# A change to a kernel

A Trainium2 kernel in Tile for eight cores. Each change is traced through the code before it is run; then its result is given, and at the end why.

## The inputs

From the reference program:

~~~python
kernel_name = 'mk_adj_preln_d4_adj_r2_abf3d5'
~~~

The reference program's inputs, by name, type and shape, before any split over the cores:

~~~text
x: bfloat16 [3327, 256]
adj: bfloat16 [3327, 3327]
L1_gnn_W_sa: bfloat16 [256, 256]
L1_gnn_a_sa: bfloat16 [1, 512]
L1_gnn_W_gcnb: bfloat16 [256, 256]
L1_gnn_b_gcnb: bfloat16 [256]
L1_gnn_Wa: bfloat16 [1, 512]
L1_gnn_ba: bfloat16 [1]
L1_gnn_Wb: bfloat16 [1, 512]
L1_gnn_bb: bfloat16 [1]
L2_gnn_Wq: bfloat16 [256, 256]
L2_gnn_bq: bfloat16 [256]
L2_gnn_Wk: bfloat16 [256, 256]
L2_gnn_bk: bfloat16 [256]
L2_gnn_Wv: bfloat16 [256, 256]
L2_gnn_bv: bfloat16 [256]
L3_gnn_W_stack: bfloat16 [2, 256, 512]
~~~

## The kernel

This version passes the check below. Lines that stand in the diff are not repeated here, as marked.

~~~python
from contextlib import contextmanager
import concourse.bass as bass
from concourse import mybir
F32 = mybir.dt.float32
BF = mybir.dt.bfloat16
ACT = mybir.ActivationFunctionType
ALU = mybir.AluOpType
AX = mybir.AxisListType
N = 3327
D = 256
OWN = 416
# ... lines 12 to 17 stand in the diff
class K:
    def __init__(self, tc, ins, out):
        self.tc, self.nc, self.ins, self.out = tc, tc.nc, ins, out
    def jts(self, c):
# ... lines 22 to 27 stand in the diff
        nc, sb, ins = self.nc, self.const, self.ins
        iota_r = sb.tile([128, 128], F32, name="iota_r")
        iota_c = sb.tile([128, 1], F32, name="iota_c")
        nc.gpsimd.iota(iota_r[:], [[1, 128]], base=0, channel_multiplier=0, allow_small_or_imprecise_dtypes=True)
        nc.gpsimd.iota(iota_c[:], [[0, 1]], base=0, channel_multiplier=1, allow_small_or_imprecise_dtypes=True)
        self.ident = sb.tile([128, 128], BF, name="ident")
# ... lines 34 to 39 stand in the diff
    def load_rows(self):
        nc, ins = self.nc, self.ins
        eng = nc.sync
        pid = eng.partition_id()
        r0 = eng.snap(pid * OWN)
        last = eng.snap((pid * 2911 + 2911) // 7)
        self.x16, self.adjr = [], []
        for t in range(4):
            x = self.const.tile([128, D], BF, name=f"x16_{t}")
            self.x16.append(x)
        for t in range(4):
            n = TW[t] if t < 3 else 31
            eng.dma_start(out=self.x16[t][:n, :], in_=ins["x"][bass.ds(r0 + t * 128, n), :])
        eng.dma_start(out=self.x16[3][31:32, :], in_=ins["x"][bass.ds(last, 1), :])
# ... lines 54 to 60 stand in the diff
            self.adjr.append(a)
    def load_weights(self):
        nc, sb, ins = self.nc, self.const, self.ins
        q = nc.scalar
        def nat(name, ap, pool=None):
            w = (pool or sb).tile([128, 2, ap.shape[1]], BF, name=name)
            q.dma_start(out=w[:], in_=ap.rearrange("(k p) e -> p k e", p=128))
            return w
        def rowb(name, ap1):
            n = ap1.shape[0]
            t = sb.tile([128, n], BF, name=name)
            q.dma_start(out=t[:], in_=ap1.rearrange("(o n) -> o n", o=1).partition_broadcast(128) if False else ap1.unsqueeze(0).broadcast_to([128, n]))
            return t
        def col(name, ap1):
            t = sb.tile([128, 2], BF, name=name)
            q.dma_start(out=t[:], in_=ap1.rearrange("(k p) -> p k", p=128))
            return t
        self.Wsa = nat("Wsa", ins["L1_gnn_W_sa"][:, :])
        self.Wg = sb.tile([128, 2, 258], BF, name="Wg")
        q.dma_start(out=self.Wg[:, :, :256], in_=ins["L1_gnn_W_gcnb"][:, :].rearrange("(k p) e -> p k e", p=128))
        wa, wb = ins["L1_gnn_Wa"][0, :], ins["L1_gnn_Wb"][0, :]
        self.au = col("au", ins["L1_gnn_a_sa"][0, 0:256])
        self.av = col("av", ins["L1_gnn_a_sa"][0, 256:512])
        ca1, cb1 = col("ca1", wa[0:256]), col("cb1", wb[0:256])
        self.ca2, self.cb2 = col("ca2", wa[256:512]), col("cb2", wb[256:512])
        self.bab = sb.tile([128, 2], BF, name="bab")
        q.dma_start(out=self.bab[:, 0:1], in_=ins["L1_gnn_ba"][:].unsqueeze(0).broadcast_to([128, 1]))
        q.dma_start(out=self.bab[:, 1:2], in_=ins["L1_gnn_bb"][:].unsqueeze(0).broadcast_to([128, 1]))
        self.bg = rowb("bg", ins["L1_gnn_b_gcnb"][:])
        self.bv = rowb("bv", ins["L2_gnn_bv"][:])
        self.bqc = col("bqc", ins["L2_gnn_bq"][:])
        Wq = nat("P", ins["L2_gnn_Wq"][:, :], self.Pp)
        self.Wk = nat("Wk", ins["L2_gnn_Wk"][:, :])
        Wv = nat("P", ins["L2_gnn_Wv"][:, :], self.Pp)
        self.W1, W2 = [], []
        for l in range(2):
            w = nat(f"W3_{l}", ins["L3_gnn_W_stack"][l, :, :])
            self.W1.append(w)
            W2.append(w)
        nc.gpsimd.tensor_copy(self.Wg[:, :, 256], ca1[:])
        nc.gpsimd.tensor_copy(self.Wg[:, :, 257], cb1[:])
        self.bqf = sb.tile([128, 2], F32, name="bqf")
# ... lines 103 to 109 stand in the diff
                    nc.tensor.transpose(pv[:, ke, kd * 128:(kd + 1) * 128],
                                        src[:, kd, off + ke * 128:off + ke * 128 + 128], self.ident[:])
            nc.vector.tensor_copy(o[:], pv)
            return o
        WsaT = tr("WsaT", self.Wsa, 0)
        self.WqT = tr("WqT", Wq, 0)
        self.WvT = tr("WvT", Wv, 0)
        self.W2T = [tr(f"W2T_{l}", W2[l], 256) for l in range(2)]
        ps = self.ms()
        av = sb.tile([128, 2, 2], BF, name="avlr")
        nc.gpsimd.tensor_copy(av[:, :, 0], self.au[:])
        nc.gpsimd.tensor_copy(av[:, :, 1], self.av[:])
        for kd in range(2):
            for ke in range(2):
                nc.tensor.matmul(ps[:, kd * 2:kd * 2 + 2], WsaT[:, ke, kd * 128:(kd + 1) * 128], av[:, ke, :],
                                 start=ke == 0, stop=ke == 1)
        wf = sb.tile([128, 2, 2], F32, name="wf")
        nc.vector.tensor_copy(wf[:], ps[:, 0:4].rearrange("p (k c) -> p k c", k=2))
        self.wv = sb.tile([128, 2, 6], BF, name="wv")
        lo = sb.tile([128, 2, 2], F32, name="wlo")
        for c, s in ((0, 1), (2, 0)):
            nc.vector.tensor_copy(self.wv[:, :, c], wf[:, :, s])
            nc.vector.tensor_tensor(lo[:, :, s], wf[:, :, s], self.wv[:, :, c], ALU.subtract)
            nc.vector.tensor_copy(self.wv[:, :, c + 1], lo[:, :, s])
        nc.vector.tensor_copy(self.wv[:, :, 4], self.ca2[:])
        nc.vector.tensor_copy(self.wv[:, :, 5], self.cb2[:])
        self.wlr = sb.tile([128, 2, 2, 128], BF, name="wlr")
        for k in range(2):
            for c in range(2):
                nc.vector.tensor_copy(self.wlr[:, k, c, :], self.wv[:, k, 2 + c:3 + c].broadcast_to([128, 128]))
    def ln(self, x, out, n):
        nc, w = self.nc, self.work
        st = w.tile([128, 6], F32, name="lnst")
        mv = w.tile([128, 2], F32, name="lnmv")
        nc.vector.bn_stats(st[:n], x)
        nc.vector.bn_aggr(mv[:n], st[:n])
        ve = w.tile([128, 1], F32, name="lnve")
# ... lines 147 to 155 stand in the diff
        hTg = [self.gat.tile([128, 8, 2 * TW[c]], BF, name=f"hTg_{c}") for c in range(4)] if with_T else []
        outs = [g[:] for g in hg + hTg]
        with self.tc.collective(replica_groups=[list(range(8))], shared_outs=outs, sems=len(outs)) as cc:
            self.cc, self.nhg, self.nhTg = cc, hg, hTg
            yield
        self.hg, self.hTg = hg, hTg
    def send(self, t, h, hT=None):
        cc = self.cc
        if hT is not None:
            inc = cc.remote_dma_broadcast_einops(self.nhTg[t][:], hT, remote_sem=cc.sems[4 + t], repeat="R d f -> S d R f")
            cc.wait_inc(cc.sems[4 + t], inc, acquire=[self.nhTg[t][:]])
        pat = dict(repeat="R p f -> S p R f") if t < 3 else dict(repeat="R (q p) f -> S (R p) q f", sizes={"p": 16})
        inc = cc.remote_dma_broadcast_einops(self.nhg[t][:], h, remote_sem=cc.sems[t], **pat)
        cc.wait_inc(cc.sems[t], inc, acquire=[self.nhg[t][:]])
    def transpose_own(self, src, n, name):
        nc = self.nc
        ps = self.msb()
        o = self.keep.tile([128, 2, n], BF, name=name, bufs=2 if name.startswith("hT") else 1)
        pv = ps[:, :2 * n].rearrange("p (k i) -> p k i", k=2)
        for k in range(2):
            nc.tensor.transpose(pv[:, k, :], src[:n, k * 128:(k + 1) * 128], self.ident[:n, :n])
        nc.vector.tensor_copy(o[:], pv)
        return o
    def jslice(self, jt):
        c = jt // 8
        return self.hg[c][:, jt - c * 8, :]
    def layer0(self):
        nc, w, tc = self.nc, self.work, self.tc
        with self.exchange(HW, False):
            for t in range(4):
                n = TW[t]
                h = w.tile([128, HW], BF, name=f"h0_{t}", bufs=1)
                nc.vector.memset(h[:, 256:260], 1.0)
                self.ln(self.x16[t][:n, :], h[:n, :256], n)
                self.send(t, h[:n, :])
        self.adjT = self.const.tile([128, NJ, OWN], BF, name="adjT")
        self.maskT = self.big.tile([128, NJ, OWN], BF, name="maskT")
        self.tailc = []
        self.x1 = []
        for t in range(4):
            n = TW[t]
            tcol = self.const.tile([128, 2, 8, 16], BF, name=f"tailc_{t}")
            self.tailc.append(tcol)
            av = self.adjr[t][:n, :].rearrange("i (r x) -> i r x", r=8)
            nc.gpsimd.tensor_copy(tcol[:n], av[:, :, 384:416].rearrange("i r (q p) -> i q r p", q=2))
            for c in range(4):
                jts = self.jts(c)
                ps = self.psT.tile([128, 8, 128], BF, name="pt")
                for ji, jt in enumerate(jts):
                    src = av[:, ji, c * 128:(c + 1) * 128] if c < 3 else tcol[:n, ji, :, :].rearrange("i r p -> i (r p)")
                    nc.tensor.transpose(ps[:, ji, :n], src, self.ident[:n, :n])
                dst = self.adjT[:, jts[0]:jts[-1] + 1, t * 128:t * 128 + n]
                if c % 2 == 0:
                    nc.scalar.copy(dst, ps[:, :len(jts), :n])
# ... lines 210 to 236 stand in the diff
            nc.vector.scalar_tensor_tensor(x1[:n], tm[:n, :256], rd[:n, 0:1], self.x16[t][:n, :], ALU.mult, ALU.add)
            self.x1.append(x1)
            self.publish1(t)
    def publish1(self, t):
        nc, w = self.nc, self.work
        n = TW[t]
        if t == 0:
            self.SLb = self.big.tile([128, OWN], F32, name="SLb")
            self.sm = []
        h = w.tile([128, HW], BF, name=f"h1_{t}", bufs=1)
        nc.vector.memset(h[:, 256:258], 1.0)
        self.ln(self.x1[t][:n], h[:n, :256], n)
        hT = self.transpose_own(h, n, f"hT_{t}")
        ps = self.ms()
        for k in range(2):
            nc.tensor.matmul(ps[:n, 0:6], hT[:, k, :], self.wv[:, k, :], start=k == 0, stop=k == 1)
        s = self.keep.tile([128, 6], F32, name=f"sm_{t}")
        nc.vector.tensor_copy(s[:n], ps[:n, 0:6])
        nc.vector.tensor_tensor(s[:n, 0:1], s[:n, 0:1], s[:n, 1:2], ALU.add)
        nc.vector.tensor_copy(h[:n, 258:259], s[:n, 0:1])
        nc.vector.tensor_tensor(h[:n, 259:260], s[:n, 0:1], h[:n, 258:259], ALU.subtract)
        self.send(t, h[:n, :])
        self.sm.append(s)
        ps = self.ms()
        i = 0
        for k in range(2):
            for c in range(2):
                nc.tensor.matmul(ps[:, :n], self.wlr[:, k, c, :], hT[:, k, :], start=i == 0, stop=i == 3)
                i += 1
        nc.scalar.copy(self.SLb[:, t * 128:t * 128 + n], ps[:, :n])
    def layer1(self):
        nc, w = self.nc, self.work
        SLb, sm = self.SLb, self.sm
        eT = self.maskT
        for c in range(4):
            jts = self.jts(c)
            nj = len(jts)
            sr = w.tile([128, 8], F32, name="sr")
            nc.vector.tensor_tensor(sr[:, :nj], self.hg[c][:, :, 258], self.hg[c][:, :, 259], ALU.add)
# ... lines 276 to 304 stand in the diff
            z2 = w.tile([128, 2], F32, name="z2")
            nc.vector.tensor_tensor(z2[:n], pb[:n, 256:258], sm[t][:n, 4:6], ALU.add)
            nc.vector.tensor_tensor(z2[:n], z2[:n], self.bab[:n], ALU.add)
            a = self.keep.tile([128, 2], F32, name=f"att_{t}")
            nc.scalar.activation(z2[:n], z2[:n], ACT.Tanh, scale=0.5)
            nc.vector.tensor_scalar(a[:n], z2[:n], 0.5, 0.5, ALU.mult, ALU.add)
            g = self.keep.tile([128, 256], F32, name=f"gb_{t}")
            nc.vector.tensor_tensor(g[:n], pb[:n, :256], self.bg[:n], ALU.add)
            nc.vector.tensor_scalar(g[:n], g[:n], a[:n, 1:2], None, ALU.mult)
            at.append(a)
            gb.append(g)
            x1h = self.x1[t]
            nc.gpsimd.tensor_scalar(x1h[:n], x1h[:n], 1.0, 0.5, ALU.mult, ALU.add)
        self.x2 = []
        self.at, self.gb = at, gb
        with self.exchange(D, True):
            self.layer1_rows()
    def layer1_rows(self):
        nc, w = self.nc, self.work
# ... lines 324 to 333 stand in the diff
            nc.scalar.activation(sl[:n], sl[:n], ACT.Exp)
            rden = w.tile([128, 1], F32, name="rden")
            nc.vector.scalar_tensor_tensor(rden[:n], sl[:n], 1e-5, pe[:n, 256:257], ALU.mult, ALU.add)
            nc.vector.reciprocal(rden[:n], rden[:n])
            nc.vector.tensor_tensor(rden[:n], rden[:n], at[t][:n, 0:1], ALU.mult)
            xi = w.tile([128, 256], BF, name="xi")
            nc.scalar.activation(xi[:n], pe[:n, :256], ACT.Copy, scale=rden[:n, 0:1])
            xiT = self.transpose_own(xi, n, f"tsT_{t}")
# ... lines 342 to 348 stand in the diff
            nc.vector.scalar_tensor_tensor(x2[:n], pre[:n], 0.5, self.x1[t][:n], ALU.mult, ALU.add)
            self.x2.append(x2)
            self.publish_att(t, x2, "a", self.WqT, self.Wk, self.bqf, 1.0 / 16.0)
            nc.gpsimd.tensor_tensor(x2[:n], x2[:n], self.bv[:n], ALU.add)
    def publish_att(self, t, x, tag, Wa, Wb, bias, scale):
        n = TW[t]
        if t == 0:
            self.h, self.qp = [], []
        if tag is not None:
            h = self.keep.tile([128, D], BF, name=f"h{tag}_{t}")
            self.ln(x[:n], h[:n, :], n)
        else:
            h = x
        hT = self.transpose_own(h, n, f"hT_{t}")
        self.send(t, h[:n, :], hT[:].rearrange("p k i -> p (k i)"))
        self.h.append(h)
        self.qp.append(self.q_two(t, hT, Wa, Wb, bias, scale))
# ... lines 366 to 429 stand in the diff
            self.nc.tensor.matmul(py[:n, :256], OT[:, k, :n], W[:, k, 0:256], start=k == 0, stop=k == 1)
        return py
    def q_two(self, t, hT, Wa, Wb, bias, scale):
        nc, w = self.nc, self.work
        n = TW[t]
        p1 = self.ms()
        q = w.tile([128, 2, 128], BF, name="q1")
        for e in range(2):
            for k in range(2):
                nc.tensor.matmul(p1[:, e * 128:e * 128 + n], Wa[:, k, e * 128:(e + 1) * 128], hT[:, k, :],
                                 start=k == 0, stop=k == 1)
        for e in range(2):
            if bias is None:
                nc.scalar.copy(q[:, e, :n], p1[:, e * 128:e * 128 + n])
            else:
                nc.scalar.activation(q[:, e, :n], p1[:, e * 128:e * 128 + n], ACT.Identity, bias=bias[:, e:e + 1])
        p2 = self.ms()
        qp = self.keep.tile([128, 2, n], BF, name=f"qp_{t}", bufs=2)
        for e in range(2):
            for k in range(2):
                nc.tensor.matmul(p2[:, e * 128:e * 128 + n], Wb[:, k, e * 128:(e + 1) * 128], q[:, k, :n],
                                 start=k == 0, stop=k == 1)
        nc.vector.tensor_scalar(qp[:], p2[:, :256].rearrange("p (k i) -> p k i", k=2)[:, :, :n], scale, None, ALU.mult)
        return qp
    def layer2(self):
        nc, w = self.nc, self.work
        self.x3 = []
        def finish(t, OT, rinv):
            n = TW[t]
            py = self.proj(OT, n, self.WvT)
            x3 = self.keep.tile([128, D], F32, name=f"xa_{t}")
            nc.vector.scalar_tensor_tensor(x3[:n], py[:n, :256], rinv[:n, 0:1], self.x2[t][:n], ALU.mult, ALU.add)
            self.x3.append(x3)
            self.publish_att(t, x3, "b", self.W1[0], self.W2T[0], None, 1.0)
        with self.exchange(D, True):
            self.attention("add", finish)
    def layer3(self):
        nc, w = self.nc, self.work
        hb = self.h
# ... lines 469 to 475 stand in the diff
            self.publish_att(t, o, None, self.W1[1], self.W2T[1], None, 1.0)
        with self.exchange(D, True):
            self.attention("mul", finish_a)
        hx = self.h
        gl = [self.gat.tile([128, 8, D], BF, name=f"hg_{t}") if t < 3 else self.gat.tile([128, 8, D], BF, name="hTg_0") for t in range(4)]
# ... lines 481 to 487 stand in the diff
            nc.vector.tensor_tensor(o[:n], y[:n], self.x3[t][:n], ALU.add)
            cc = self.cc
            inc = cc.remote_dma_broadcast_einops(gl[t][:n], o[:n, :], remote_sem=cc.sems[t], repeat="R p f -> S p R f")
            cc.wait_inc(cc.sems[t], inc, acquire=[gl[t][:n]])
            out = self.out
            eng = nc.sync
            m = n if t < 3 else 31
            eng.dma_start(out=out[0:7 * OWN, :].rearrange("(r x) d -> x r d", r=7)[t * 128:t * 128 + n], in_=gl[t][:n, 0:7, :])
            eng.dma_start(out=out[7 * OWN + t * 128:7 * OWN + t * 128 + m, :], in_=gl[t][:m, 7, :])
        with self.tc.collective(replica_groups=[list(range(8))], shared_outs=[g[:] for g in gl], sems=4) as self.cc:
            self.attention("mul", finish_b)
    def run(self):
        tc = self.tc
# ... lines 501 to 508 stand in the diff
            self.layer0()
            self.layer1()
            self.layer2()
            self.layer3()
def kernel(tc, ins, outs):
    K(tc, ins, outs[0]).run()
~~~

## The check

Each version is built for the chip and then run in the instruction-level simulator with its race detector on. The run must end, and the outputs must be finite and agree with the reference within bounds. A version can fail by a data race, a semaphore race, a deadlock, NaN or inf, wrong values, a read of memory that it has not written, or a refusal by the build. The simulator fills memory that was never written with NaN and refuses most reads of bytes that still belong to an earlier tile. Tile gives a tile its slot at its first write; tiles of one tag take their slots in the order in which the code first writes them, while other ready work may be reordered; a deadlock over slots is found when the kernel is built.

## Change 1, to the kernel above

~~~diff
--- before.py
+++ after.py
@@ -12,6 +12,8 @@
 TW = [128, 128, 128, 32]
 NJ = 26
 EPS = 1e-5
+GT = [[0, 1, 2, 3, 4, 5, 6], [8, 9, 10, 11, 12, 13, 14], [16, 17, 18, 19, 20, 21, 22], [7, 15, 23, 24, 25]]
+SC = [(i * 512, 512) for i in range(6)] + [(3072, 255)]
 HW = 260
 def input_shard_spec():
     return {}
@@ -22,6 +24,8 @@
         return range(c * 8, c * 8 + 8) if c < 3 else range(24, 26)
     def ms(self):
         return self.psM.tile([128, 512], F32, name="m")
+    def ss(self):
+        return self.psS.tile([128, 512], F32, name="s")
     def msb(self):
         return self.psM.tile([128, 1024], BF, name="m")
     def setup(self):
@@ -34,6 +38,14 @@
         nc.vector.tensor_scalar(self.ident[:], iota_r[:], iota_c[:, 0:1], None, ALU.is_equal)
         self.ident2 = sb.tile([128, 128], BF, name="ident2")
         nc.vector.tensor_scalar(self.ident2[:], iota_r[:], iota_c[:, 0:1], 2.0, ALU.is_equal, ALU.mult)
+        self.identF = sb.tile([128, 128], F32, name="identF")
+        nc.vector.tensor_scalar(self.identF[:], iota_r[:], iota_c[:, 0:1], None, ALU.is_equal)
+        self.G = sb.tile([128, 32], F32, name="G")
+        nc.vector.tensor_reduce(self.G[:], self.identF[:].rearrange("p (g i) -> p i g", g=4), AX.X, ALU.add)
+        self.Gb = sb.tile([128, 32], BF, name="Gb")
+        nc.vector.tensor_copy(self.Gb[:], self.G[:])
+        self.one = sb.tile([1, 1], F32, name="one")
+        nc.vector.memset(self.one[:], 1.0)
         self.pw = sb.tile([128, 2], F32, name="pw")
         nc.vector.memset(self.pw[:, 0:1], -0.5)
         nc.vector.memset(self.pw[:, 1:2], 0.5)
@@ -54,7 +66,10 @@
         for t in range(4):
             n = TW[t] if t < 3 else 31
             a = self.const.tile([128, N + 1], BF, name=f"adjr_{t}")
-            nc.vector.memset(a[:TW[t], N:N + 1], 0.0)
+            if t < 3:
+                nc.vector.memset(a[:, N:N + 1], 0.0)
+            else:
+                nc.gpsimd.memset(a[:], 0.0)
             eng.dma_start(out=a[:n, :N], in_=ins["adj"][bass.ds(r0 + t * 128, n), :])
             if t == 3:
                 eng.dma_start(out=a[31:32, :N], in_=ins["adj"][bass.ds(last, 1), :])
@@ -103,7 +118,7 @@
         nc.gpsimd.tensor_copy(self.bqf[:], self.bqc[:])
         def tr(name, src, off):
             ps = self.msb()
-            o = sb.tile([128, 2, 256], BF, name=name)
+            o = self.work.tile([128, 2, 256], BF, name="PT", bufs=2) if name == "WsaT" else sb.tile([128, 2, 256], BF, name=name)
             pv = ps[:, :512].rearrange("p (e d) -> p e d", e=2)
             for ke in range(2):
                 for kd in range(2):
@@ -147,9 +162,9 @@
         nc.vector.tensor_scalar(ve[:n], mv[:n, 1:2], EPS, None, ALU.add)
         rs = w.tile([128, 1], F32, name="lnrs")
         nc.gpsimd.tensor_tensor(rs[:n], ve[:n], self.pw[:n, 0:1], ALU.pow)
-        nm = w.tile([128, 1], F32, name="lnnm")
-        nc.vector.tensor_scalar(nm[:n], mv[:n, 0:1], rs[:n, 0:1], -1.0, ALU.mult, ALU.mult)
-        nc.scalar.activation(out, x, ACT.Relu, bias=nm[:n, 0:1], scale=rs[:n, 0:1])
+        xm = w.tile([128, D], F32, name="tm")
+        nc.vector.tensor_scalar(xm[:n], x, mv[:n, 0:1], 0.0, ALU.subtract, ALU.max)
+        nc.vector.tensor_scalar(out, xm[:n], rs[:n, 0:1], None, ALU.mult)
     @contextmanager
     def exchange(self, width, with_T):
         hg = [self.gat.tile([128, len(self.jts(c)), width], BF, name=f"hg_{c}") for c in range(4)]
@@ -210,27 +225,56 @@
                 else:
                     nc.vector.tensor_copy(dst, ps[:, :len(jts), :n])
                 nc.vector.tensor_scalar(self.maskT[:, jts[0]:jts[-1] + 1, t * 128:t * 128 + n], dst, 0.0, None, ALU.is_gt)
+        self.adjTt = self.const.tile([128, 7, 4, 32], BF, name="adjTt")
+        nc.gpsimd.memset(self.adjTt[:], 0.0)
+        for g in range(4):
+            for u, jt in enumerate(GT[g]):
+                nc.gpsimd.tensor_copy(self.adjTt[:, u, g, :], self.adjT[:, jt, 384:416])
         with self.exchange(HW, False):
             self.layer0_rows()
+    def fold(self, dst_ps, parts, cols):
+        for p, o in zip(parts, dst_ps):
+            self.nc.tensor.matmul(o[:32, :cols], self.G[:], p[:, :cols], start=True, stop=True)
+    def tail_mm(self, m, width):
+        nc = self.nc
+        ps = self.ss()
+        for jt in range(NJ):
+            g = jt % 4
+            nc.tensor.matmul(ps[32 * g:32 * g + 32, :width], m[:, jt, 384:416], self.jslice(jt)[:, :width],
+                             start=jt < 4, stop=jt >= NJ - 4, skip_group_check=True)
+        return ps
     def layer0_rows(self):
         nc, w = self.nc, self.work
         for t in range(4):
             n = TW[t]
-            ps = self.psS.tile([128, 1024], F32, name="s")
-            for jt in range(NJ):
-                for o, m in ((0, self.adjT), (512, self.maskT)):
-                    nc.tensor.matmul(ps[:n, o:o + 257], m[:, jt, t * 128:t * 128 + n], self.jslice(jt)[:, :257],
-                                     start=jt == 0, stop=jt == NJ - 1)
+            if t < 3:
+                psa, psm = self.ss(), self.ss()
+                for jt in range(NJ):
+                    for o, m in ((psa, self.adjT), (psm, self.maskT)):
+                        nc.tensor.matmul(o[:n, :257], m[:, jt, t * 128:t * 128 + n], self.jslice(jt)[:, :257],
+                                         start=jt == 0, stop=jt == NJ - 1)
+            else:
+                parts = []
+                for i, m in enumerate((self.maskT, self.adjT)):
+                    pp = self.tail_mm(m, 257)
+                    sp = w.tile([128, 257], F32, name=("part0", "Pt")[i], bufs=1)
+                    if i:
+                        nc.vector.tensor_copy(sp[:], pp[:, :257])
+                    else:
+                        nc.scalar.copy(sp[:], pp[:, :257])
+                    parts.append(sp)
+                psm, psa = self.ms(), self.ms()
+                self.fold((psm, psa), parts, 257)
             nrm = w.tile([128, 1], F32, name="nrm")
             cnt = w.tile([128, 1], F32, name="cnt")
-            nc.vector.tensor_copy(cnt[:n], ps[:n, 768:769])
+            nc.vector.tensor_copy(cnt[:n], psm[:n, 256:257])
             nc.gpsimd.tensor_tensor(nrm[:n], cnt[:n], self.pw[:n, 1:2], ALU.pow)
             nc.vector.tensor_scalar(nrm[:n], nrm[:n], 1e-12, None, ALU.max)
             rn = w.tile([128, 1], F32, name="rn")
             nc.vector.reciprocal(rn[:n], nrm[:n])
             tm = w.tile([128, 257], F32, name="tm")
-            nc.scalar.activation(tm[:n], ps[:n, 512:769], ACT.Copy, scale=rn[:n, 0:1])
-            nc.vector.tensor_tensor(tm[:n], tm[:n], ps[:n, 0:257], ALU.add)
+            nc.scalar.activation(tm[:n], psm[:n, 0:257], ACT.Copy, scale=rn[:n, 0:1])
+            nc.vector.tensor_tensor(tm[:n], tm[:n], psa[:n, 0:257], ALU.add)
             rd = w.tile([128, 1], F32, name="rd")
             nc.vector.reciprocal(rd[:n], tm[:n, 256:257])
             x1 = self.keep.tile([128, D], F32, name=f"xa_{t}")
@@ -276,29 +320,38 @@
             srm = w.tile([128, 8], F32, name="srm")
             nc.gpsimd.tensor_scalar(srm[:, :nj], sr[:, :nj], -0.01, 0.0, ALU.mult, ALU.add)
             for ji, jt in enumerate(jts):
-                z = w.tile([128, OWN], F32, name="z", bufs=2)
+                z = w.tile([128, OWN], F32, name="PT", bufs=2)
                 nc.vector.tensor_scalar(z[:], SLb[:], sr[:, ji:ji + 1], 0.0, ALU.add, ALU.max)
                 e = w.tile([128, OWN], BF, name="e", bufs=2)
                 nc.scalar.activation(e[:], z[:], ACT.Exp, scale=-0.99, bias=srm[:, ji:ji + 1])
                 nc.vector.tensor_tensor(eT[:, jt, :], e[:], self.maskT[:, jt, :], ALU.mult)
-        ps = self.psS.tile([128, 1024], F32, name="s")
+        pa, pb = self.ss(), self.ss()
+        acc = [pa[:, 0:256], pa[:, 256:512], pb[:, 0:256]]
         for c in range(4):
-            for t in range(4):
-                n = TW[t]
+            for t in range(3):
                 for jt in self.jts(c):
-                    nc.tensor.matmul(ps[:n, t * 256:t * 256 + 256], self.adjT[:, jt, t * 128:t * 128 + n],
-                                     self.jslice(jt)[:, :256], start=(jt == 0 and t % 2 == 0), stop=jt == NJ - 1,
-                                     skip_group_check=True)
+                    nc.tensor.matmul(acc[t], self.adjT[:, jt, t * 128:t * 128 + 128], self.jslice(jt)[:, :256],
+                                     start=(jt == 0 and t != 1), stop=jt == NJ - 1, skip_group_check=True)
         tsb = []
-        for t in range(4):
-            n = TW[t]
+        for t in range(3):
             o = self.keep.tile([128, 256], BF, name=f"tsb_{t}")
-            nc.scalar.copy(o[:n], ps[:n, t * 256:t * 256 + 256])
+            nc.scalar.copy(o[:], acc[t])
             tsb.append(o)
+        pp = self.tail_mm(self.adjT, 256)
+        o = self.keep.tile([128, 256], BF, name="tsb_3")
+        nc.scalar.copy(o[:], pp[:, :256])
+        tsb.append(o)
         at, gb = [], []
         for t in range(4):
             n = TW[t]
-            tsT = self.transpose_own(tsb[t], n, f"tsT_{t}")
+            if t < 3:
+                tsT = self.transpose_own(tsb[t], n, f"tsT_{t}")
+            else:
+                pp = self.ms()
+                tsT = self.keep.tile([128, 2, 32], BF, name="tsT_3")
+                for k in range(2):
+                    nc.tensor.matmul(pp[:, k * 32:k * 32 + 32], tsb[3][:, k * 128:(k + 1) * 128], self.Gb[:], start=True, stop=True)
+                nc.vector.tensor_copy(tsT[:], pp[:, :64].rearrange("p (k i) -> p k i", k=2))
             pb = self.ms()
             for k in range(2):
                 nc.tensor.matmul(pb[:n, :258], tsT[:, k, :], self.Wg[:, k, :], start=k == 0, stop=k == 1)
@@ -324,10 +377,17 @@
         sm, at, gb, eT = self.sm, self.at, self.gb, self.maskT
         for t in range(4):
             n = TW[t]
-            pe = self.psS.tile([128, 1024], F32, name="s")
-            for jt in range(NJ):
-                nc.tensor.matmul(pe[:n, :257], eT[:, jt, t * 128:t * 128 + n], self.jslice(jt)[:, :257],
-                                 start=jt == 0, stop=jt == NJ - 1)
+            if t < 3:
+                pe = self.ss()
+                for jt in range(NJ):
+                    nc.tensor.matmul(pe[:n, :257], eT[:, jt, t * 128:t * 128 + n], self.jslice(jt)[:, :257],
+                                     start=jt == 0, stop=jt == NJ - 1)
+            else:
+                pp = self.tail_mm(eT, 257)
+                sp = w.tile([128, 257], F32, name="part0", bufs=1)
+                nc.vector.tensor_copy(sp[:], pp[:, :257])
+                pe = self.ms()
+                self.fold((pe,), (sp,), 257)
             sl = w.tile([128, 1], F32, name="sl")
             nc.vector.tensor_tensor(sl[:n], sm[t][:n, 2:3], sm[t][:n, 3:4], ALU.add)
             nc.vector.tensor_scalar(sl[:n], sl[:n], 0.01, 80.0, ALU.mult, ALU.min)
@@ -342,7 +402,7 @@
             px = self.ms()
             for k in range(2):
                 nc.tensor.matmul(px[:n, :256], xiT[:, k, :], self.Wsa[:, k, :], start=k == 0, stop=k == 1)
-            pre = w.tile([128, 256], F32, name="pre")
+            pre = w.tile([128, 256], F32, name="tm")
             nc.vector.tensor_tensor(pre[:n], px[:n, :256], gb[t][:n], ALU.add)
             nc.scalar.activation(pre[:n], pre[:n], ACT.Tanh, scale=0.5)
             x2 = self.keep.tile([128, D], F32, name=f"xb_{t}")
@@ -366,64 +426,153 @@
     def attention(self, mode, finish):
         nc, w = self.nc, self.work
         hg, hTg, qp = self.hg, self.hTg, self.qp
-        for t in range(4):
-            n = TW[t]
+        for t in range(3):
             P = self.Pp.tile([128, N + 1], BF, name="P")
-            nm = w.tile([128, 4], F32, name="nm")
-            ss = w.tile([128, 4], F32, name="ss")
-            nc.gpsimd.memset(P[:n, N:N + 1], 0.0)
+            nm = w.tile([128, 7], F32, name="nm")
+            ss = w.tile([128, 7], F32, name="ss")
+            nc.gpsimd.memset(P[:, N:N + 1], 0.0)
+            for i, (c0, wd) in enumerate(SC):
+                ps = self.ss()
+                c, hf = i // 2, i % 2
+                o = ps[:] if c < 3 else ps[:, :256]
+                for k in range(2):
+                    nc.tensor.matmul(o, qp[t][:, k, :], self.krhs(hTg, c, hf * 4, hf * 4 + 4, k),
+                                     start=k == 0, stop=(k == 1 and mode == "mul"))
+                if mode == "add":
+                    nc.tensor.matmul(o, self.ident2[:], self.arhs(t, c, hf * 4, hf * 4 + 4), start=False, stop=True)
+                nc.vector.tensor_reduce(nm[:, i:i + 1], ps[:, :wd], AX.X, ALU.max, negate=True)
+                nc.scalar.activation(P[:, c0:c0 + wd], ps[:, :wd], ACT.Exp, bias=nm[:, i:i + 1],
+                                     accum_out=ss[:, i:i + 1])
+            nM = w.tile([128, 1], F32, name="nM")
+            nc.vector.tensor_reduce(nM[:], nm[:], AX.X, ALU.min)
+            cf = w.tile([128, 7], F32, name="cf")
+            nc.scalar.activation(cf[:], nm[:], ACT.Exp, scale=-1.0, bias=nM[:, 0:1])
+            for i, (c0, wd) in enumerate(SC):
+                eng = nc.vector if i < 4 else nc.gpsimd
+                eng.tensor_scalar(P[:, c0:c0 + wd], P[:, c0:c0 + wd], cf[:, i:i + 1], 1.0, ALU.mult, ALU.mult)
+            sc = w.tile([128, 7], F32, name="sc")
+            nc.vector.tensor_tensor(sc[:], cf[:], ss[:], ALU.mult)
+            rinv = w.tile([128, 1], F32, name="rinv")
+            nc.vector.tensor_reduce(rinv[:], sc[:], AX.X, ALU.add)
+            nc.vector.reciprocal(rinv[:], rinv[:])
+            po = self.ms()
             for c in range(4):
-                ps = self.psS.tile([128, 1024], F32, name="s")
-                wd = 1024 if c < 3 else 255
-                for hf in range(2 if c < 3 else 1):
-                    o = ps[:n, hf * 512:(hf + 1) * 512] if c < 3 else ps[:n, :256]
-                    for k in range(2):
-                        if c < 3:
-                            rhs = hTg[c][:, hf * 4:hf * 4 + 4, k * 128:(k + 1) * 128]
-                        else:
-                            rhs = hTg[c][:, :, k * 32:(k + 1) * 32].rearrange("d r (q p) -> d q r p", q=2)
-                        nc.tensor.matmul(o, qp[t][:, k, :], rhs, start=k == 0, stop=(k == 1 and mode == "mul"))
-                    if mode == "add":
-                        if c < 3:
-                            rhs = self.adjr[t][:n, :].rearrange("i (r x) -> i r x", r=8)[:, hf * 4:hf * 4 + 4, c * 128:(c + 1) * 128]
-                        else:
-                            rhs = self.tailc[t][:n].rearrange("i q r p -> i (q r p)")
-                        nc.tensor.matmul(o, self.ident2[:n, :n], rhs, start=False, stop=True)
-                nc.vector.tensor_reduce(nm[:n, c:c + 1], ps[:n, :wd], AX.X, ALU.max, negate=True)
-                nc.scalar.activation(P[:n, c * 1024:c * 1024 + wd], ps[:n, :wd], ACT.Exp, bias=nm[:n, c:c + 1],
-                                     accum_out=ss[:n, c:c + 1])
-            nM = w.tile([128, 1], F32, name="nM")
-            nc.vector.tensor_reduce(nM[:n], nm[:n], AX.X, ALU.min)
-            cf = w.tile([128, 4], F32, name="cf")
-            nc.scalar.activation(cf[:n], nm[:n], ACT.Exp, scale=-1.0, bias=nM[:n, 0:1])
-            sc = w.tile([128, 4], F32, name="sc")
-            nc.vector.tensor_tensor(sc[:n], cf[:n], ss[:n], ALU.mult)
-            rinv = w.tile([128, 1], F32, name="rinv")
-            nc.vector.tensor_reduce(rinv[:n], sc[:n], AX.X, ALU.add)
-            nc.vector.reciprocal(rinv[:n], rinv[:n])
-            po = self.psO.tile([128, 512], F32, name="o")
-            for c in range(4):
-                wd = 1024 if c < 3 else 255
-                Pc = P[:n, c * 1024:c * 1024 + wd]
-                nc.vector.tensor_scalar(Pc, Pc, cf[:n, c:c + 1], None, ALU.mult)
                 jts = self.jts(c)
                 nj = len(jts)
                 pt = self.psT.tile([128, 8, 128], BF, name="pt")
                 for ji, jt in enumerate(jts):
-                    nc.tensor.transpose(pt[:, ji, :n], P[:n, jt * 128:(jt + 1) * 128], self.ident[:n, :n])
+                    nc.tensor.transpose(pt[:, ji, :], P[:, jt * 128:(jt + 1) * 128], self.ident[:])
                 PT = w.tile([128, 8, 128], BF, name="PT", bufs=2)
                 if mode == "mul":
-                    nc.vector.tensor_tensor(PT[:, :nj, :n], pt[:, :nj, :n],
-                                            self.adjT[:, jts[0]:jts[-1] + 1, t * 128:t * 128 + n], ALU.mult)
+                    nc.vector.tensor_tensor(PT[:, :nj], pt[:, :nj], self.adjT[:, jts[0]:jts[-1] + 1, t * 128:t * 128 + 128], ALU.mult)
                 else:
-                    nc.scalar.copy(PT[:, :nj, :n], pt[:, :nj, :n])
+                    nc.scalar.copy(PT[:, :nj], pt[:, :nj])
                 for ji, jt in enumerate(jts):
                     for k in range(2):
-                        nc.tensor.matmul(po[:, k * 128:k * 128 + n], hg[c][:, ji, k * 128:(k + 1) * 128], PT[:, ji, :n],
+                        nc.tensor.matmul(po[:, k * 128:k * 128 + 128], hg[c][:, ji, k * 128:(k + 1) * 128], PT[:, ji, :],
                                          start=(jt == 0 and k == 0), stop=jt == NJ - 1, skip_group_check=True)
             OT = w.tile([128, 2, 128], BF, name="OT")
-            nc.scalar.copy(OT[:, :, :n], po[:, :256].rearrange("p (k i) -> p k i", k=2)[:, :, :n])
+            nc.scalar.copy(OT[:], po[:, :256].rearrange("p (k i) -> p k i", k=2))
             finish(t, OT, rinv)
+        finish(3, *self.attention_tail(mode, hg, hTg, qp[3]))
+    def krhs(self, hTg, c, r0, r1, k):
+        if c < 3:
+            return hTg[c][:, r0:r1, k * 128:(k + 1) * 128]
+        return hTg[c][:, :, k * 32:(k + 1) * 32].rearrange("d r (q p) -> d q r p", q=2)
+    def arhs(self, t, c, r0, r1):
+        if c < 3:
+            return self.adjr[t][:].rearrange("i (r x) -> i r x", r=8)[:, r0:r1, c * 128:(c + 1) * 128]
+        return self.tailc[t][:].rearrange("i q r p -> i (q r p)")
+    def attention_tail(self, mode, hg, hTg, q):
+        nc, w = self.nc, self.work
+        h3t = w.tile([128, 2, 128], BF, name="h3t", bufs=1)
+        for k in range(2):
+            nc.gpsimd.tensor_copy(h3t[:, k, :].rearrange("d (r p) -> d r p", r=8), hTg[3][:, :, k * 32 + 16:k * 32 + 32])
+        banks = [self.ss(), self.ss()]
+        nc.vector.memset(banks[1][96:128, 127:384], -1e30)
+        runs = [(0, 0, g, g, 0, 4) for g in range(3)] + [(0, 128 * c, 3, c, 7, 8) for c in range(3)] + \
+               [(0, 384, 3, 3, 0, 1)] + [(1, 0, g, g, 4, 7) for g in range(3)] + [(1, 0, 3, 3, 1, 2)]
+        first = {}
+        for k in range(3 if mode == "add" else 2):
+            for b, col, g, c, r0, r1 in runs:
+                wd = 128 * (r1 - r0)
+                if b == 1 and c == 3:
+                    wd = 127
+                if k < 2:
+                    lhsT = q[:, k, :]
+                    rhs = self.krhs(hTg, c, r0, r1, k)
+                else:
+                    lhsT = self.ident2[:, :32]
+                    rhs = self.arhs(3, c, r0, r1)
+                if c == 3:
+                    if k < 2:
+                        rhs = hTg[3][:, :, k * 32 + 16 * r0:k * 32 + 16 * r0 + 16]
+                        if wd == 127:
+                            rhs = h3t[:, k, :127]
+                    else:
+                        rhs = rhs[:, r0 * 128:r0 * 128 + wd]
+                st = (b, g) not in first
+                first[(b, g)] = 1
+                nc.tensor.matmul(banks[b][32 * g:32 * g + 32, col:col + wd], lhsT, rhs, start=st,
+                                 stop=k == (2 if mode == "add" else 1), skip_group_check=True)
+        W2 = (512, 384)
+        nmb = w.tile([128, 2], F32, name="nmb")
+        for b in range(2):
+            nc.vector.tensor_reduce(nmb[:, b:b + 1], banks[b][:, :W2[b]], AX.X, ALU.max, negate=True)
+        nm = w.tile([128, 1], F32, name="nmt")
+        nc.vector.tensor_tensor(nm[:], nmb[:, 0:1], nmb[:, 1:2], ALU.min)
+        P = w.tile([128, 896], BF, name="Pt", bufs=1)
+        ss = w.tile([128, 2], F32, name="sst")
+        for b in range(2):
+            nc.scalar.activation(P[:, b * 512:b * 512 + W2[b]], banks[b][:, :W2[b]], ACT.Exp, bias=nm[:, 0:1],
+                                 accum_out=ss[:, b:b + 1])
+        pm = self.ms()
+        nc.tensor.transpose(pm[0:1, :128], nm[:, 0:1], self.identF[:])
+        mrow = w.tile([1, 32], F32, name="mrow")
+        nc.vector.tensor_reduce(mrow[:], pm[0:1, :128].rearrange("o (g i) -> o i g", g=4), AX.X, ALU.min)
+        mrep = w.tile([1, 4, 32], F32, name="mrep")
+        nc.vector.tensor_copy(mrep[:], mrow[:].unsqueeze(1).broadcast_to([1, 4, 32]))
+        pm2 = self.ms()
+        nc.tensor.matmul(pm2[:, 0:1], mrep[:].rearrange("o g i -> o (g i)"), self.one[:], start=True, stop=True)
+        nM = w.tile([128, 1], F32, name="nMt")
+        nc.vector.tensor_copy(nM[:], pm2[:, 0:1])
+        cf = w.tile([128, 1], F32, name="cft")
+        nc.scalar.activation(cf[:], nm[:], ACT.Exp, scale=-1.0, bias=nM[:, 0:1])
+        C = w.tile([128, 32], BF, name="Ct")
+        nc.vector.tensor_scalar(C[:], self.Gb[:], cf[:, 0:1], None, ALU.mult)
+        s2 = w.tile([128, 2], BF, name="s2t")
+        sf = w.tile([128, 1], F32, name="sft")
+        nc.vector.tensor_tensor(sf[:], ss[:, 0:1], ss[:, 1:2], ALU.add)
+        nc.vector.tensor_copy(s2[:, 0:1], sf[:])
+        nc.vector.tensor_tensor(s2[:, 1:2], sf[:], s2[:, 0:1], ALU.subtract)
+        pt = self.psT.tile([128, 8, 128], BF, name="pt")
+        for u in range(7):
+            nc.tensor.transpose(pt[:, u, :], P[:, u * 128:(u + 1) * 128], self.ident[:])
+        PT = w.tile([128, 8, 128], BF, name="PT", bufs=2)
+        if mode == "mul":
+            nc.vector.tensor_tensor(PT[:, :7], pt[:, :7], self.adjTt[:].rearrange("p u g i -> p u (g i)"), ALU.mult)
+        else:
+            nc.scalar.copy(PT[:, :7], pt[:, :7])
+        po = self.ms()
+        for u in range(7):
+            for g in range(4):
+                if u < len(GT[g]):
+                    jt = GT[g][u]
+                    nc.tensor.matmul(po[32 * g:32 * g + 32, :256], PT[:, u, 32 * g:32 * g + 32],
+                                     hg[jt // 8][:, jt % 8, :256], start=u == 0, stop=u == len(GT[g]) - 1,
+                                     skip_group_check=True)
+        op = w.tile([128, 256], BF, name="opt")
+        nc.scalar.copy(op[:], po[:, :256])
+        pc = self.ms()
+        for k in range(2):
+            nc.tensor.matmul(pc[:, k * 32:k * 32 + 32], op[:, k * 128:(k + 1) * 128], C[:], start=True, stop=True)
+        nc.tensor.matmul(pc[:32, 64:66], C[:], s2[:], start=True, stop=True)
+        rinv = w.tile([128, 1], F32, name="rinv")
+        nc.vector.tensor_reduce(rinv[:32], pc[:32, 64:66], AX.X, ALU.add)
+        nc.vector.reciprocal(rinv[:32], rinv[:32])
+        OT = w.tile([128, 2, 128], BF, name="OT")
+        nc.scalar.copy(OT[:, :, :32], pc[:, :64].rearrange("p (k i) -> p k i", k=2))
+        return OT, rinv
     def proj(self, OT, n, W):
         py = self.ms()
         for k in range(2):
@@ -469,7 +618,7 @@
         def finish_a(t, OT, rinv):
             n = TW[t]
             py = self.proj(OT, n, self.W1[0])
-            y = w.tile([128, D], F32, name="y")
+            y = w.tile([128, D], F32, name="tm")
             nc.vector.scalar_tensor_tensor(y[:n], py[:n, :256], rinv[:n, 0:1], hb[t][:n, :], ALU.mult, ALU.add)
             o = self.keep.tile([128, D], BF, name=f"ha_{t}")
             nc.vector.scalar_tensor_tensor(o[:n], y[:n], 0.01, y[:n], ALU.mult, ALU.max)
@@ -481,7 +630,7 @@
         def finish_b(t, OT, rinv):
             n = TW[t]
             py = self.proj(OT, n, self.W1[1])
-            y = w.tile([128, D], F32, name="y")
+            y = w.tile([128, D], F32, name="tm")
             nc.vector.scalar_tensor_tensor(y[:n], py[:n, :256], rinv[:n, 0:1], hx[t][:n, :], ALU.mult, ALU.add)
             nc.vector.scalar_tensor_tensor(y[:n], y[:n], 0.01, y[:n], ALU.mult, ALU.max)
             o = self.keep.tile([128, D], BF, name=f"fin_{t}")
@@ -501,8 +650,8 @@
         with tc.sbuf_pool(name="const", bufs=1) as self.const, tc.sbuf_pool(name="keep", bufs=1) as self.keep, \
              tc.sbuf_pool(name="gat", bufs=2) as self.gat, tc.sbuf_pool(name="big", bufs=1) as self.big, \
              tc.sbuf_pool(name="work", bufs=2) as self.work, tc.sbuf_pool(name="Pp", bufs=2) as self.Pp, \
-             tc.psum_pool(name="psS", bufs=2) as self.psS, tc.psum_pool(name="psT", bufs=2) as self.psT, \
-             tc.psum_pool(name="psO", bufs=1) as self.psO, tc.psum_pool(name="psM", bufs=1) as self.psM:
+             tc.psum_pool(name="psS", bufs=3) as self.psS, tc.psum_pool(name="psT", bufs=2) as self.psT, \
+             tc.psum_pool(name="psM", bufs=3) as self.psM:
             self.setup()
             self.load_rows()
             self.load_weights()
~~~

### Trace

1. The hunks, in order.
 - Constants `GT` (four lists of j tiles) and `SC` (six spans of 512 and one of 255); `ss()` on tag "s" is now one bank.
 - `setup` adds `identF`, `G`, `Gb`, `one`.
 - `load_rows`: `adjr_3` is zeroed on all 128 partitions.
 - `tr`: WsaT moves to work tag "PT".
 - `ln`: subtract, max and multiply on VectorE through tag "tm".
 - `layer0` builds `adjTt`; `fold` and `tail_mm` are new; `layer0_rows` splits t<3 from t=3.
 - `layer1`: z moves to tag "PT", accumulators in `pa`, `pb`, tail through `tail_mm` and `Gb`; the tail of `layer1_rows` goes through `tail_mm` and `fold`.
 - `attention` is rewritten for t<3; `krhs`, `arhs` and `attention_tail` are new.
 - `pre` and `y` move to tag "tm"; the PSUM pools become psS 3, psT 2, psM 3.

2. PSUM space. A "s" tile is 512 × 4 = 2048 bytes, a "pt" tile 8 × 128 × 2 = 2048, and an "m" tile 2048. So 3 + 2 + 3 = 8 banks, exactly what the Trainium skill's PSUM page gives. It fits.

3. SBUF growth. Const gains 512 + 128 + 64 + 4 + 1792 bytes and loses WsaT's 1024. Work loses z, y and pre (3328 + 2048 + 2048) and gains h3t 512, part0 1028, Pt 1792, mrep 1024, opt 1024 and small columns. The net is small, and the total cannot be formed.

4. `G`: the reduce over g of `identF` viewed as "p i g" gives G[p,i] = 1 where p mod 32 = i. `fold` thus sums partitions i, 32+i, 64+i and 96+i. The pairing `(self.maskT, self.adjT)` with `(psm, psa)` agrees.

5. `ln`: relu((x−mean)·rs) equals max(x−mean, 0)·rs because rs is positive. Does "tm" collide with the `tm` of `layer0_rows`? That one is last read in x1's `scalar_tensor_tensor`, before `publish1` calls `ln`, and there are two slots. No cycle arises.

6. `tail_mm`: jt=0..3 have start set on quadrants 0..3; jt=4 accumulates in quadrant 0; jt=22..25 stop in quadrants 2, 3, 0, 1. `first_mm` clears only the quadrants written, so the four groups of one bank are independent. Output starts 0, 32, 64, 96 are legal column tiles. `maskT` and `adjT` have columns 384:416 written by t=3 with n=32.

7. `layer1` accumulators: acc[0] and acc[1] share bank `pa`. acc[0] starts at jt=0 and clears the bank; acc[1] never starts and its first write finds clear bits, so it overwrites. Its matmuls come after acc[0]'s start, and matmuls complete in program order. acc[2] starts in `pb`. Both are held while `tail_mm` takes the third slot. This is sound.

8. tsT_3: `tsb[3]` as stationary [128,128] with `Gb` [128,32] gives [d, 32]; all 128 partitions of tsb_3 are written by `nc.scalar.copy(o[:], pp[:, :256])`. The result matches `tsT[:, k, :]` with n=32.

9. `attention`, t=0: i=0 gives c=0, hf=0; i=3 gives c=1, hf=1; i=6 gives c=3 with 256 columns of which 255 are reduced. In "add" mode the bias uses `arhs(t, ...)` over all partitions, and n=128, so `adjr[t]` and `tailc[t]` are full for t<3. Seven maxima, seven cf, seven rescales cover 3327 columns; column N of P is memset. Good.

10. `attention_tail` layout. Bank 0, g=0..2 holds r 0..3 (u=0..3), bank 1 holds r 4..6 (u=4..6). For g=3, bank 0 holds r=7 of c=0,1,2, then q=0 of c=3; bank 1 holds 127 columns of q=1. This matches `GT`. `nc.vector.memset(banks[1][96:128, 127:384], -1e30)` fills the rest, so the reductions over 512 and 384 columns read written PSUM. Each (b, g) has one start.

11. `attention_tail`, operands of the k=2 trip in "add" mode: `lhsT = self.ident2[:, :32]` and `rhs = self.arhs(3, c, r0, r1)`. The contraction now covers 128 partitions where the removed code used `self.ident2[:n, :n]` and `[:n]`. Who writes partitions 32..127 of the rhs?
 For c<3 it is `self.adjr[3][:]`, and `nc.gpsimd.memset(a[:], 0.0)` writes all 128 partitions. That half closes.
 For c==3, `arhs` returns `self.tailc[t][:].rearrange("i q r p -> i (q r p)")`, all 128 partitions of `tailc_3`. Its only writer is `nc.gpsimd.tensor_copy(tcol[:n], av[:, :, 384:416]...)` with n = TW[3] = 32. That line is printed and not in any hunk; `tcol` has no memset. The tile is in the bufs=1 const pool under its own name `tailc_3`, so nobody else writes those bytes.

12. Does the slice spare it? `rhs = rhs[:, r0 * 128:r0 * 128 + wd]` cuts columns only: 0:128 for bank 0 and 128:255 for bank 1. Partitions 32..127 remain. Rows 32..127 of `ident2[:, :32]` are zero, but the bytes were never written and hold NaN, and 0 × NaN is NaN. The path is taken: `layer2` calls `self.attention("add", finish)`, which calls `attention_tail` with t=3. It happens on every schedule and every core.

13. Remaining places. The fp32 transpose of `nm` into `pm[0:1, :128]` and the K=1 matmul of `mrep` with `one` spread each row's minimum over its four quadrants; cf, C and s2 are written on all partitions. In the tail's output matmuls, u=0 starts each quadrant and u=6 (or u=4 for g=3) ends it. `pc` takes three single matmuls in disjoint columns; a later start clears bits, not data. `pm`, `pm2`, `po` and `pc` rotate through three "m" slots, each released by an earlier reader.

14. Weighing. One fault stands: the matmul in `layer2`'s tail reads 96 partitions of `tailc_3` that no instruction writes. No data race, slot cycle or illegal operand was found ahead of it. The symptom would be either the refused or flagged unwritten read itself, or the NaN it puts in partitions 96..127 of both banks. The read comes first, so the forecast is a failure by a read of never-written memory, with NaN as the near alternative.

Verdict before the run: it reads memory that it has not written, or goes out of bounds (chance of passing: 4 in 100).

### Result

The version read memory that it had not written, or went out of bounds.

~~~text
concourse.bass_interp.WorkerFailure: Worker process crashed during simulation: 1 (exit code 1), 2 (exit code 1), 3 (exit code 1), 4 (exit code 1), 5 (exit code 1), 6 (exit code 1), 7 (exit code 1), 8 (exit code 1)
Worker 1 raised RuntimeError: Attempt to read data for sbuf tensor tailc_3_452 (id: 84) accessed memory that's partially uninitialized
(The other workers' errors are in this exception's `raised`, and on stderr.)
~~~

## Trying a fix

Step 11 found this fault. The sbuf tensor `tailc_3_452` (id: 84) is the tile `tailc_3`: `tcol[:n]` writes its partitions 0 to 31, and the tail's `arhs` reads all 128, hence "partially uninitialized". The repair tried here writes partitions 32 to 127 before that read.

~~~diff
--- before.py
+++ after.py
@@ -212,4 +212,6 @@
             tcol = self.const.tile([128, 2, 8, 16], BF, name=f"tailc_{t}")
             self.tailc.append(tcol)
+            if t == 3:
+                nc.gpsimd.memset(tcol[:], 0.0)
             av = self.adjr[t][:n, :].rearrange("i (r x) -> i r x", r=8)
             nc.gpsimd.tensor_copy(tcol[:n], av[:, :, 384:416].rearrange("i r (q p) -> i q r p", q=2))
~~~

The memset writes all 128 partitions of `tailc_3`, and the copy then replaces partitions 0 to 31; Tile orders the two writes. Partitions 32 to 127 meet zero rows of `ident2[:, :32]` and add zero. No tile and no byte is added. The remaining risk is a second fault hidden behind this one, in the code of `attention_tail` after the "add" matmuls or in the later "mul" calls; the layout there recounts well. Chance of passing: 82 in 100.

The patched version passed the check.

The run confirms that writing the rest of `tailc_3` closes the fault and that nothing behind it fails the check; the patched version was not run on a chip. The patch cures the fault: the added rows are real zeros. It gives up no part of the change and costs one more Pool write, which the copy must follow. The reader could be mended instead, with `ident2` and `tailc[3]` cut to 32 partitions for c=3; that was not run.

## Why change 1 failed

The deciding rule comes from the check: a matmul's read of bytes that were never written is refused, even where the other operand is zero. The earlier code was protected by `self.ident2[:n, :n]` and `self.tailc[t][:n]`, which contract over the written partitions only.

On a chip the rows meet zeros of `ident2`; finite leftovers would vanish, while NaN or infinity among them would spoil the sums. Harm there is possible but not settled (not run).

The trace in hindsight. The forecast of the trace was right, and steps 11 and 12 decided it. Step 14's doubt between the refused read and the NaN it would carry is settled: the read is refused first. Step 3 is too cautious in saying that the total cannot be formed: the pool tiles are declared in the printed kernel or in the diff, and the weight widths from `ap.shape[1]` and the bias lengths from `ap1.shape[0]` follow from the list of inputs. The build reached simulation, so space sufficed. The patched version keeps every other part of the change, so the closures in steps 5 to 10 and 13 agree with its pass in the simulator.

To carry over. When a matmul's operands are widened from `[:n]` to all partitions, check for each operand, and for each branch that picks one, that some instruction writes the added partitions; zeros in the other operand do not make unwritten bytes readable.
